# Retuned load and store pacing, a fifth output slot paid for by aliased start-up buffers, and a last tile that reuses the ordinary row path with a finer score copy

A Trainium2 kernel in raw Bass, reviewed for correctness before it was run.

## The reference

~~~python
import numpy as np
import jax
import jax.numpy as jnp
def _softmax(x, axis=-1):
    return jax.nn.softmax(x, axis=axis)
def _gelu(x):
    return jax.nn.gelu(x, approximate=True)
def _silu(x):
    return jax.nn.silu(x)
def _sigmoid(x):
    return jax.nn.sigmoid(x)
def _layernorm(x, axis=-1, eps=1e-05):
    m = jnp.mean(x, axis=axis, keepdims=True)
    v = jnp.var(x, axis=axis, keepdims=True)
    return (x - m) / jnp.sqrt(v + eps)
def _scatter_add(tgt, idx, src, axis=0):
    return tgt.at[idx].add(src)
def _segment_sum(src, seg, n):
    return jax.ops.segment_sum(src, seg, n)
kernel_name = 'mk_rec_standalone_d1_rec_r8_cd14e1'
def setup_inputs(seed: int=0):
    np.random.seed(seed)
    _w = jnp.asarray
    def _rec_inputs():
        import jax
        import jax.numpy as jnp
        _rk = jax.random.key(seed)
        r_F = -7.10856e-05 + 0.999911 * jax.random.normal(jax.random.fold_in(_rk, 1), (2048, 64, 128), jnp.float32)
        return r_F
    r_F = _rec_inputs()
    def _L0_rec_setup():
        import jax, jax.numpy as jnp
        import numpy as np
        B, NF, D = (1024, 64, 128)
        key = jax.random.key(seed)
        k1, k2, k3, k4 = jax.random.split(key, 4)
        F = jax.random.normal(k1, (B, NF, D), dtype=jnp.float32)
        W = jax.random.normal(k2, (NF, NF, D), dtype=jnp.float32) * 0.05
        K_w = jax.random.normal(k3, (D, D), dtype=jnp.float32) * (1.0 / np.sqrt(D))
        Q_w = jax.random.normal(k4, (D, D), dtype=jnp.float32) * (1.0 / np.sqrt(D))
        return {'F': F, 'W': W, 'K_w': K_w, 'Q_w': Q_w}
    _L0_rec_all = _L0_rec_setup()
    _L0_rec_in = {k: v for k, v in _L0_rec_all.items() if k in ('W', 'K_w', 'Q_w')}
    del _L0_rec_all
    return {'r_F': r_F, 'L0_rec_W': _L0_rec_in['W'], 'L0_rec_K_w': _L0_rec_in['K_w'], 'L0_rec_Q_w': _L0_rec_in['Q_w']}
def reference(r_F, L0_rec_W, L0_rec_K_w, L0_rec_Q_w):
    import jax
    import jax.numpy as jnp
    def _L0_rec_ref(F, W, K_w, Q_w):
        import jax, jax.numpy as jnp
        import numpy as np
        B, NF, D = (1024, 64, 128)
        Kf = jnp.einsum('bjd,ed->bje', F, K_w)
        S = jnp.einsum('bid,bjd->bij', F, Kf)
        out = jnp.einsum('bij,ijd->bid', S, W)
        out = out + jnp.einsum('bid,ed->bie', F, Q_w)
        return out
    y = _L0_rec_ref(r_F, L0_rec_W, L0_rec_K_w, L0_rec_Q_w)
    return y
_drawn_inputs = setup_inputs
def setup_inputs(seed=0):
    import zlib
    import numpy as np
    out = dict(_drawn_inputs(seed))
    spreads = {}
    factors = {}
    for name, (base, spread) in spreads.items():
        noise = np.random.default_rng([zlib.crc32(name.encode()), seed]).standard_normal(out[name].shape)
        drawn = base * np.exp(spread * noise) if base else spread * noise
        out[name] = jnp.asarray(drawn.astype(out[name].dtype))
    for name, factor in factors.items():
        out[name] = (out[name] * factor).astype(out[name].dtype)
    return out
~~~

## The kernel before

This version passed the check below.

~~~python
from contextlib import ExitStack
import concourse.bass as bass
from concourse import mybir
F32 = mybir.dt.float32
F32R = mybir.dt.float32r
ALU = mybir.AluOpType
COPY = mybir.ActivationFunctionType.Copy
P = 128
D = 128
N = 64
B = 2048
TILES = B // P
UNITS = 8
UB = P // UNITS
TOK = UB * N
KP = UB // 2
HALF = N // 2
IR = HALF // UNITS
BANK = 512
CK = BANK // (2 * N)
CHUNKS = UNITS * TOK // BANK
FIRST = 4
PIECES = FIRST * TOK // BANK
PAIRS = UNITS // 2
RING = 6
SPLIT = 3
OBUF = 4
WARM = 8
BOTH = [v for v in range(FIRST, TILES * UNITS) if v in (4, 5) or v >= UNITS and v % UNITS in (0, 4, 6)]
def build(nc, f_0, f_t, k_t, q_t, w, out):
    with ExitStack() as ctx:
        def sbuf(name, shape, dt=F32):
            return ctx.enter_context(nc.sbuf_tensor(name, shape, dt))
        def psum(name, shape):
            return ctx.enter_context(nc.psum_tensor(name, shape, F32))
        def sem(name):
            return ctx.enter_context(nc.semaphore(name))
        f_ring = sbuf("f_ring", [D, RING, 2, KP, 2, N])
        f_hi = sbuf("f_hi", [D, SPLIT, TOK], F32R)
        f_lo = sbuf("f_lo", [D, SPLIT, TOK], F32R)
        kf = sbuf("kf", [D, UNITS, KP, 2, N])
        s_t = sbuf("s_t", [P, HALF, P])
        w_sb = sbuf("w_sb", [P, HALF, D])
        q_out = sbuf("q_out", [D, 2, N, P])
        o_sb = sbuf("o_sb", [D, OBUF, 2, IR * P])
        k_raw = sbuf("k_raw", [D, D])
        q_raw = sbuf("q_raw", [D, D])
        k_hi = sbuf("k_hi", [D, D], F32R)
        k_lo = sbuf("k_lo", [D, D], F32R)
        q_hi = sbuf("q_hi", [D, D], F32R)
        q_lo = sbuf("q_lo", [D, D], F32R)
        zeros = sbuf("zeros", [D, BANK], F32R)
        ps = psum("ps", [P, 8, BANK])
        f_half = [sem(f"f_half{n}") for n in range(4)]
        f_first = [sem(f"f_first{n}") for n in range(PIECES)]
        f_in = [sem(f"f_in{n}") for n in range(RING)]
        k_in, q_in, w_in = sem("k_in"), sem("q_in"), sem("w_in")
        o_stored = [sem(f"o_stored{n}") for n in range(OBUF)]
        zeros_done = sem("zeros_done")
        khi_done, klo_done = sem("khi_done"), sem("klo_done")
        qhi_done, qlo_done = sem("qhi_done"), sem("qlo_done")
        fhi_first, fhi_dve, flo_first = sem("fhi_first"), sem("fhi_dve"), sem("flo_first")
        fhi_done, flo_done = sem("fhi_done"), sem("flo_done")
        k_done, kf_copied = sem("k_done"), sem("kf_copied")
        q_done, q_copied = sem("q_done"), sem("q_copied")
        s_done, s_copied, s_copied_act = sem("s_done"), sem("s_copied"), sem("s_copied_act")
        o_done, out_done = sem("o_done"), sem("out_done")
        def wait(eng, semaphore, count):
            if count > 0:
                eng.wait_ge(semaphore, count)
        def f_cols(c):
            return f_ring[:, c // 4, c // 2 % 2, c % 2 * CK:(c % 2 + 1) * CK, :, :].rearrange("d k h i -> d (k h i)")
        def f_half_cols(h):
            return f_ring[:, 0, 0, h * (CK // 2):(h + 1) * (CK // 2), :, :].rearrange("d k h i -> d (k h i)")
        def half_cols(h):
            return slice(h * (BANK // 2), (h + 1) * (BANK // 2))
        def piece_cols(c):
            return slice(c % 2 * BANK, (c % 2 + 1) * BANK)
        def f_unit(v):
            return f_ring[:, v // 2 % RING, v % 2, :, :, :].rearrange("d k h i -> d (k h i)")
        def f_loads(v):
            return v // 2 // RING + (1 if v // 2 % RING >= 2 else 0)
        def scores_of(p):
            return ps[:, 2 * p:2 * p + 2, :].rearrange("p e (k s m) -> p s m (e k)", k=KP, s=2)
        def same_cols(p):
            return slice(2 * p * KP, 2 * (p + 1) * KP)
        def cross_cols(p):
            return slice(N + 2 * p * KP, N + 2 * (p + 1) * KP)
        lower, upper = slice(0, N), slice(N, P)
        block = ctx.enter_context(nc.Block())
        @block.sync
        def _(sp):
            def load_half(h):
                sp.dma_start(f_half_cols(h), f_0[h // 2, :, half_cols(h % 2)]).then_inc(f_half[h], 16)
            def load_first(c):
                sp.dma_start(f_cols(c), f_0[c, :, :]).then_inc(f_first[c], 16)
            def load_f(p):
                sp.dma_start(f_ring[:, p % RING, :, :, :, :].rearrange("d u k h i -> d (u k h i)"),
                             f_t[p, :, :]).then_inc(f_in[p % RING], 16)
            def load_next(t, j):
                p = t * PAIRS + j + RING
                if p < TILES * PAIRS:
                    sp.wait_ge(s_done, t * UNITS + 2 * j + 2)
                    load_f(p)
            def store(t, k):
                n = t * UNITS + k
                sp.wait_ge(out_done, n + 1)
                sp.dma_start(out[t, k, :, :],
                             o_sb[:, n % OBUF, :, :].rearrange("d s n -> d (s n)")).then_inc(o_stored[n % OBUF], 16)
            load_half(0)
            load_half(2)
            load_half(3)
            for c in range(2, PIECES):
                load_first(c)
            for p in range(2, RING):
                load_f(p)
            sp.dma_start(w_sb[:, :, :].rearrange("j m d -> j (m d)"), w).then_inc(w_in, 16)
            for t in range(TILES):
                if t >= 1:
                    for k in range(4, 7):
                        store(t - 1, k)
                load_next(t, 0)
                if t >= 1:
                    store(t - 1, 7)
                for j in range(1, PAIRS):
                    load_next(t, j)
                for k in range(4):
                    store(t, k)
            for k in range(4, UNITS):
                store(TILES - 1, k)
            for n in range(OBUF):
                sp.wait_ge(o_stored[n], 16 * (TILES * UNITS // OBUF))
        @block.scalar
        def _(act):
            def split_half(h):
                act.wait_ge(f_half[h], 16)
                nc.scalar.activation(f_hi[:, 0, half_cols(h)], f_half_cols(h), COPY).then_inc(fhi_first, 1)
            def split_first(c):
                act.wait_ge(f_first[c], 16)
                wait(act, q_done, 2 * (c // 2 - SPLIT) + 2)
                nc.scalar.activation(f_hi[:, c // 2 % SPLIT, piece_cols(c)], f_cols(c), COPY).then_inc(fhi_first, 1)
            def split_f(v):
                if v >= TILES * UNITS:
                    return
                act.wait_ge(f_in[v // 2 % RING], 16 * f_loads(v))
                act.wait_ge(q_done, 2 * (v - SPLIT) + 2)
                nc.scalar.activation(f_hi[:, v % SPLIT, :], f_unit(v), COPY).then_inc(fhi_done, 1)
            def copy_kf(t, c):
                act.wait_ge(k_done, t * CHUNKS + c + 1)
                nc.scalar.activation(kf[:, c // 2, c % 2 * CK:(c % 2 + 1) * CK, :, :].rearrange("d k h i -> d (k h i)"),
                                     ps[:, 2 * c % 8, :], COPY).then_inc(kf_copied, 1)
            def copy_q(t, c):
                act.wait_ge(q_done, t * CHUNKS + c + 1)
                if c == 0:
                    wait(act, out_done, (t - 1) * UNITS)
                at = c * CK
                nc.scalar.activation(
                    q_out[:, t % 2, :, :].rearrange("d i (h b) -> d i h b", h=2)[:, :, :, at:at + CK],
                    ps[:, (2 * c + 1) % 8, :].rearrange("d (k h i) -> d i h k", k=CK, h=2),
                    COPY).then_inc(q_copied, 1)
            def copy_s(t, p):
                act.wait_ge(s_done, t * UNITS + 2 * p + 2)
                src, same, cross = scores_of(p), same_cols(p), cross_cols(p)
                nc.scalar.activation(s_t[:, :, same], src[:, 0, :, :], COPY)
                nc.scalar.activation(s_t[upper, :, cross], src[lower, 1, :, :], COPY)
                nc.scalar.activation(s_t[lower, :, cross], src[upper, 1, :, :], COPY).then_inc(s_copied_act, 1)
            act.dma_start(k_raw[:, :], k_t).then_inc(k_in, 16)
            act.dma_start(f_half_cols(1), f_0[0, :, half_cols(1)]).then_inc(f_half[1], 16)
            act.dma_start(q_raw[:, :], q_t).then_inc(q_in, 16)
            act.wait_ge(k_in, 16)
            nc.scalar.activation(k_hi[:, :], k_raw[:, :], COPY).then_inc(khi_done, 1)
            split_half(0)
            split_half(1)
            act.wait_ge(q_in, 16)
            nc.scalar.activation(q_hi[:, :], q_raw[:, :], COPY).then_inc(qhi_done, 1)
            split_half(2)
            split_half(3)
            copy_kf(0, 0)
            copy_q(0, 0)
            split_first(3)
            copy_kf(0, 1)
            copy_q(0, 1)
            copy_kf(0, 2)
            split_first(5)
            copy_q(0, 2)
            copy_kf(0, 3)
            copy_q(0, 3)
            split_first(7)
            for c in range(4, CHUNKS):
                copy_kf(0, c)
                copy_q(0, c)
                if c == 7:
                    split_f(6)
                if c == 9:
                    split_f(7)
                if c == 13:
                    split_f(9)
            split_f(10)
            for t in range(1, TILES):
                copy_s(t - 1, 1)
                copy_s(t - 1, 3)
                for c in range(CHUNKS):
                    copy_kf(t, c)
                    copy_q(t, c)
                    if c % 4 == 1:
                        split_f(t * UNITS + 3 + c // 2)
                split_f((t + 1) * UNITS + 2)
            copy_s(TILES - 1, 1)
            copy_s(TILES - 1, 3)
        @block.vector
        def _(dve):
            def low_half(h):
                dve.wait_ge(fhi_first, h + 1)
                nc.vector.tensor_tensor(f_lo[:, 0, half_cols(h)], f_half_cols(h), f_hi[:, 0, half_cols(h)].bitcast(F32),
                                        ALU.subtract).then_inc(flo_first, 1)
            def low_piece(c):
                slot, cols = c // 2 % SPLIT, piece_cols(c)
                nc.vector.tensor_tensor(f_lo[:, slot, cols], f_cols(c), f_hi[:, slot, cols].bitcast(F32),
                                        ALU.subtract).then_inc(flo_first, 1)
            def low_first(c):
                dve.wait_ge(fhi_first, (c + 7) // 2)
                low_piece(c)
            def both_first(c):
                dve.wait_ge(f_first[c], 16)
                wait(dve, q_done, 2 * (c // 2 - SPLIT) + 2)
                nc.vector.tensor_copy(f_hi[:, c // 2 % SPLIT, piece_cols(c)], f_cols(c)).then_inc(fhi_dve, 1)
                dve.wait_ge(fhi_dve, c // 2)
                low_piece(c)
            def low_unit(v):
                nc.vector.tensor_tensor(f_lo[:, v % SPLIT, :], f_unit(v), f_hi[:, v % SPLIT, :].bitcast(F32),
                                        ALU.subtract).then_inc(flo_done, 1)
            def low_f(v):
                if v >= TILES * UNITS:
                    return
                dve.wait_ge(fhi_done, sum(1 for x in range(FIRST, v + 1) if x not in BOTH))
                low_unit(v)
            def both_f(v):
                if v >= TILES * UNITS:
                    return
                dve.wait_ge(f_in[v // 2 % RING], 16 * f_loads(v))
                dve.wait_ge(q_done, 2 * (v - SPLIT) + 2)
                nc.vector.tensor_copy(f_hi[:, v % SPLIT, :], f_unit(v)).then_inc(fhi_dve, 1)
                dve.wait_ge(fhi_dve, 3 + sum(1 for x in BOTH if x <= v))
                low_unit(v)
            def copy_s(t, p):
                dve.wait_ge(s_done, t * UNITS + 2 * p + 2)
                src, same, cross = scores_of(p), same_cols(p), cross_cols(p)
                nc.vector.tensor_copy(s_t[:, :, same], src[:, 0, :, :])
                nc.vector.tensor_copy(s_t[upper, :, cross], src[lower, 1, :, :])
                nc.vector.tensor_copy(s_t[lower, :, cross], src[upper, 1, :, :]).then_inc(s_copied, 1)
            def sum_out(t, k):
                n = t * UNITS + k
                dve.wait_ge(o_done, n + 1)
                if k == 0:
                    dve.wait_ge(q_copied, (t + 1) * CHUNKS)
                wait(dve, o_stored[n % OBUF], n // OBUF * 16)
                bank = 2 * k % 8
                nc.vector.tensor_tensor(
                    o_sb[:, n % OBUF, :, :], ps[:, bank:bank + 2, :],
                    q_out[:, t % 2, :, :].rearrange("d (s m) b -> d s (m b)", s=2)[:, :, k * IR * P:(k + 1) * IR * P],
                    ALU.add).then_inc(out_done, 1)
            def sum_last(half, k):
                n = (TILES - 1) * UNITS + half * 4 + k
                dve.wait_ge(o_done, n + 1)
                if half == 0 and k == 0:
                    dve.wait_ge(q_copied, TILES * CHUNKS)
                dve.wait_ge(o_stored[n % OBUF], n // OBUF * 16)
                bank = 2 * k % 8
                nc.vector.tensor_tensor(
                    o_sb[:, n % OBUF, :, :].rearrange("d s (x b) -> d s x b", b=KP * 4),
                    ps[:, bank:bank + 2, :].rearrange("d s (x b) -> d s x b", b=KP * 4),
                    q_out[:, (TILES - 1) % 2, :, :].rearrange("d (s m) (h b) -> d s (m h) b", s=2, h=2)[
                        :, :, k * 4 * IR:(k + 1) * 4 * IR, half * KP * 4:(half + 1) * KP * 4],
                    ALU.add).then_inc(out_done, 1)
            nc.vector.memset(zeros[:, :].bitcast(F32), 0.0).then_inc(zeros_done, 1)
            dve.wait_ge(khi_done, 1)
            nc.vector.tensor_tensor(k_lo[:, :], k_raw[:, :], k_hi[:, :].bitcast(F32),
                                    ALU.subtract).then_inc(klo_done, 1)
            low_half(0)
            low_half(1)
            dve.wait_ge(qhi_done, 1)
            nc.vector.tensor_tensor(q_lo[:, :], q_raw[:, :], q_hi[:, :].bitcast(F32),
                                    ALU.subtract).then_inc(qlo_done, 1)
            low_half(2)
            low_half(3)
            for c in range(2, PIECES, 2):
                both_first(c)
                low_first(c + 1)
            both_f(4)
            both_f(5)
            low_f(6)
            low_f(7)
            both_f(8)
            low_f(9)
            for t in range(TILES):
                v = (t + 1) * UNITS
                copy_s(t, 0)
                low_f(v + 2)
                copy_s(t, 2)
                low_f(v + 3)
                both_f(v + 4)
                low_f(v + 5)
                both_f(v + 6)
                low_f(v + 7)
                both_f(v + 8)
                low_f(v + 9)
                if t < TILES - 1:
                    for k in range(UNITS):
                        sum_out(t, k)
            for half in range(2):
                for k in range(4):
                    sum_last(half, k)
        @block.tensor
        def _(pe):
            def three(dst, w_hi, w_lo, hi, lo):
                nc.tensor.matmul(dst, w_hi[:, :], hi, start=True, stop=False)
                nc.tensor.matmul(dst, w_hi[:, :], lo, start=False, stop=False)
                return nc.tensor.matmul(dst, w_lo[:, :], hi, start=False, stop=True)
            def k_product(c):
                three(ps[:, 2 * c % 8, :], k_hi, k_lo, f_hi[:, c // 2 % SPLIT, piece_cols(c)],
                      f_lo[:, c // 2 % SPLIT, piece_cols(c)]).then_inc(k_done, 1)
            def q_product(c):
                three(ps[:, (2 * c + 1) % 8, :], q_hi, q_lo, f_hi[:, c // 2 % SPLIT, piece_cols(c)],
                      f_lo[:, c // 2 % SPLIT, piece_cols(c)]).then_inc(q_done, 1)
            def k_halves(c):
                for h in range(2):
                    pe.wait_ge(flo_first, 2 * c + h + 1)
                    ins = three(ps[:, 2 * c, half_cols(h)], k_hi, k_lo, f_hi[:, 0, half_cols(2 * c + h)],
                                f_lo[:, 0, half_cols(2 * c + h)])
                ins.then_inc(k_done, 1)
            def project(t):
                for c in range(CHUNKS):
                    n = t * CHUNKS + c
                    if n < 2:
                        k_halves(n)
                        if n == 0:
                            pe.wait_ge(qlo_done, 1)
                        q_product(n)
                        continue
                    if n < PIECES:
                        pe.wait_ge(flo_first, n + 3)
                    elif n % 2 == 0:
                        pe.wait_ge(flo_done, n // 2 - FIRST + 1)
                    if c >= 4:
                        pe.wait_ge(kf_copied, n - 3)
                    elif t >= 1:
                        pe.wait_ge(s_copied_act if c % 2 else s_copied, (t - 1) * 2 + c // 2 + 1)
                    k_product(n)
                    if c >= 4:
                        pe.wait_ge(q_copied, n - 3)
                    q_product(n)
            def scores(t, e):
                v = t * UNITS + e
                for k in range(KP):
                    for h in range(2):
                        rows = f_ring[:, v // 2 % RING, v % 2, k, h, :].rearrange("d (s m) -> d s m", s=2)
                        if h:
                            rows = rows[:, ::-1, :]
                        ins = nc.tensor.matmul(ps[h * N:(h + 1) * N, e, k * N:(k + 1) * N],
                                               kf[:, e, k, h, :], rows, start=True, stop=True)
                ins.then_inc(s_done, 1)
            def scores_tile(t):
                for e in range(UNITS):
                    if t == 0:
                        pe.wait_ge(kf_copied, max(2 * e + 2, 13 + e // 2))
                        if e % 2:
                            pe.wait_ge(q_copied, 13 + e // 2)
                    elif e % 2 == 0:
                        pe.wait_ge(out_done, (t - 1) * UNITS + 5 + e // 2)
                    scores(t, e)
            def row_block(t, k):
                bank = 2 * k % 8
                for x in range(IR):
                    m = k * IR + x
                    for s in range(2):
                        half = slice(s * N, (s + 1) * N)
                        cols = s_t[half, m, :].rearrange("p (h b) -> p h b", h=2)
                        if s:
                            cols = cols[:, ::-1, :]
                        ins = nc.tensor.matmul(ps[:, bank + s, x * P:(x + 1) * P], w_sb[half, m, :], cols,
                                               start=True, stop=True)
                ins.then_inc(o_done, 1)
            def rows_tile(t):
                if t == 0:
                    pe.wait_ge(w_in, 16)
                for k in range(UNITS):
                    if k < 4:
                        pe.wait_ge(kf_copied, (t + 1) * CHUNKS + 13 + k)
                        pe.wait_ge(q_copied, (t + 1) * CHUNKS + 13 + k)
                    else:
                        pe.wait_ge(out_done, t * UNITS + k - 3)
                    row_block(t, k)
            def rows_last(part):
                t = TILES - 1
                for k in range(4):
                    if part == 0:
                        pe.wait_ge(s_copied_act if k % 2 else s_copied, t * 2 + k // 2 + 1)
                        if k == 0:
                            pe.wait_ge(s_copied_act, t * 2 + 1)
                    else:
                        pe.wait_ge(out_done, t * UNITS + k + 1)
                    bank = 2 * k % 8
                    for x in range(2 * IR):
                        m = k * 2 * IR + x
                        for s in range(2):
                            half = slice(s * N, (s + 1) * N)
                            cols = s_t[half, m, :].rearrange("p (h b) -> p h b", h=2)[
                                :, :, part * KP * 4:(part + 1) * KP * 4]
                            if s:
                                cols = cols[:, ::-1, :]
                            ins = nc.tensor.matmul(ps[:, bank + s, x * N:(x + 1) * N], w_sb[half, m, :], cols,
                                                   start=True, stop=True)
                    ins.then_inc(o_done, 1)
            pe.wait_ge(zeros_done, 1)
            for n in range(WARM):
                nc.tensor.matmul(ps[:, 0, :], zeros[:, :P], zeros[:, :], start=True, stop=True)
            pe.wait_ge(klo_done, 1)
            project(0)
            for t in range(TILES):
                scores_tile(t)
                if t < TILES - 1:
                    project(t + 1)
                    rows_tile(t)
            for part in range(2):
                rows_last(part)
def kernel(r_F, L0_rec_W, L0_rec_K_w, L0_rec_Q_w):
    import numpy as np
    import concourse.bacc as bacc
    from concourse.bass_utils import run_bass_kernel_spmd
    f = np.asarray(r_F).reshape(B // (2 * UB), 2 * TOK, D)
    arrays = {
        "f_0": np.ascontiguousarray(f[:2].reshape(PIECES, BANK, D).transpose(0, 2, 1)),
        "f_t": np.ascontiguousarray(f.transpose(0, 2, 1)),
        "k_t": np.ascontiguousarray(np.asarray(L0_rec_K_w).T),
        "q_t": np.ascontiguousarray(np.asarray(L0_rec_Q_w).T),
        "w": np.ascontiguousarray(np.asarray(L0_rec_W).reshape(2, HALF, N, D).transpose(0, 2, 1, 3)).reshape(P, HALF * D),
    }
    nc = bacc.Bacc("TRN2", target_bir_lowering=False, num_devices=1, dynamic_dma_scratch_size=1024)
    args = [nc.dram_tensor(n, a.shape, F32, kind="ExternalInput").ap() for n, a in arrays.items()]
    out = nc.dram_tensor("out", (TILES, UNITS, D, 2 * IR * P), F32, kind="ExternalOutput").ap()
    build(nc, *args, out)
    r = run_bass_kernel_spmd(nc, [arrays], core_ids=[0])
    o = np.asarray(r.results[0]["out"])
    o_most = o[:-1].reshape(TILES - 1, UNITS, D, 2, IR, 2, N).transpose(0, 6, 5, 3, 1, 4, 2).reshape(-1, N, D)
    o_last = o[-1].reshape(2, 4, D, 2, 2 * IR, 2, N // 2).transpose(0, 6, 5, 3, 1, 4, 2).reshape(-1, N, D)
    return np.ascontiguousarray(np.concatenate([o_most, o_last]))
~~~

## The change

The change gives the output ring a fifth slot. The SBUF for it comes from placing the raw K and Q weights in `s_t` and the warm-up zeros in `f_hi`, both of which are idle at the start. Ring loads are held until the next projection has advanced, and NOPs pace the projections from tile 2 on. The last tile drops its two-part row pass for the ordinary `rows_tile`. Its final score units are copied singly by both engines, and its first output block is stored in halves, to shorten the tail.

~~~diff
--- before.py
+++ after.py
@@ -23,10 +23,12 @@
 PIECES = FIRST * TOK // BANK
 PAIRS = UNITS // 2
 RING = 6
 SPLIT = 3
-OBUF = 4
+OBUF = 5
 WARM = 8
+NOPS = {2: 26}
+NOPS.update((t, 52) for t in range(3, TILES))
 BOTH = [v for v in range(FIRST, TILES * UNITS) if v in (4, 5) or v >= UNITS and v % UNITS in (0, 4, 6)]
 def build(nc, f_0, f_t, k_t, q_t, w, out):
     with ExitStack() as ctx:
         def sbuf(name, shape, dt=F32):
@@ -42,15 +44,14 @@
         s_t = sbuf("s_t", [P, HALF, P])
         w_sb = sbuf("w_sb", [P, HALF, D])
         q_out = sbuf("q_out", [D, 2, N, P])
         o_sb = sbuf("o_sb", [D, OBUF, 2, IR * P])
-        k_raw = sbuf("k_raw", [D, D])
-        q_raw = sbuf("q_raw", [D, D])
+        k_raw, q_raw = s_t[:, 0, :], s_t[:, 1, :]
         k_hi = sbuf("k_hi", [D, D], F32R)
         k_lo = sbuf("k_lo", [D, D], F32R)
         q_hi = sbuf("q_hi", [D, D], F32R)
         q_lo = sbuf("q_lo", [D, D], F32R)
-        zeros = sbuf("zeros", [D, BANK], F32R)
+        zeros = f_hi[:, 2, 0:BANK]
         ps = psum("ps", [P, 8, BANK])
         f_half = [sem(f"f_half{n}") for n in range(4)]
         f_first = [sem(f"f_first{n}") for n in range(PIECES)]
         f_in = [sem(f"f_in{n}") for n in range(RING)]
@@ -63,9 +64,9 @@
         fhi_done, flo_done = sem("fhi_done"), sem("flo_done")
         k_done, kf_copied = sem("k_done"), sem("kf_copied")
         q_done, q_copied = sem("q_done"), sem("q_copied")
         s_done, s_copied, s_copied_act = sem("s_done"), sem("s_copied"), sem("s_copied_act")
-        o_done, out_done = sem("o_done"), sem("out_done")
+        o_done, out_done, out_half = sem("o_done"), sem("out_done"), sem("out_half")
         def wait(eng, semaphore, count):
             if count > 0:
                 eng.wait_ge(semaphore, count)
         def f_cols(c):
@@ -85,8 +86,14 @@
         def same_cols(p):
             return slice(2 * p * KP, 2 * (p + 1) * KP)
         def cross_cols(p):
             return slice(N + 2 * p * KP, N + 2 * (p + 1) * KP)
+        def scores_of_unit(e):
+            return ps[:, e, :].rearrange("p (k s m) -> p s m k", k=KP, s=2)
+        def same_unit(e):
+            return slice(e * KP, (e + 1) * KP)
+        def cross_unit(e):
+            return slice(N + e * KP, N + (e + 1) * KP)
         lower, upper = slice(0, N), slice(N, P)
         block = ctx.enter_context(nc.Block())
         @block.sync
         def _(sp):
@@ -99,9 +106,13 @@
                              f_t[p, :, :]).then_inc(f_in[p % RING], 16)
             def load_next(t, j):
                 p = t * PAIRS + j + RING
                 if p < TILES * PAIRS:
-                    sp.wait_ge(s_done, t * UNITS + 2 * j + 2)
+                    if j == 0:
+                        sp.wait_ge(s_done, t * UNITS + 7)
+                    else:
+                        sp.wait_ge(s_done, t * UNITS + 2 * j + 2)
+                        sp.wait_ge(k_done, (t + 1) * CHUNKS + 4 * j - 2)
                     load_f(p)
             def store(t, k):
                 n = t * UNITS + k
                 sp.wait_ge(out_done, n + 1)
@@ -116,21 +127,26 @@
                 load_f(p)
             sp.dma_start(w_sb[:, :, :].rearrange("j m d -> j (m d)"), w).then_inc(w_in, 16)
             for t in range(TILES):
                 if t >= 1:
-                    for k in range(4, 7):
+                    for k in range(4, UNITS):
                         store(t - 1, k)
-                load_next(t, 0)
-                if t >= 1:
-                    store(t - 1, 7)
-                for j in range(1, PAIRS):
+                for j in range(PAIRS):
                     load_next(t, j)
-                for k in range(4):
-                    store(t, k)
-            for k in range(4, UNITS):
-                store(TILES - 1, k)
+                if t < TILES - 1:
+                    for k in range(4):
+                        store(t, k)
+            t = TILES - 1
+            slot = t * UNITS % OBUF
+            sp.wait_ge(out_half, 1)
+            sp.dma_start(out[t, 0, :, 0:IR * P], o_sb[:, slot, 0, :]).then_inc(o_stored[slot], 16)
+            sp.wait_ge(out_done, t * UNITS + 1)
+            sp.dma_start(out[t, 0, :, IR * P:2 * IR * P], o_sb[:, slot, 1, :]).then_inc(o_stored[slot], 16)
+            for k in range(1, UNITS):
+                store(t, k)
             for n in range(OBUF):
-                sp.wait_ge(o_stored[n], 16 * (TILES * UNITS // OBUF))
+                uses = len(range(n, TILES * UNITS, OBUF)) + (1 if n == slot else 0)
+                sp.wait_ge(o_stored[n], 16 * uses)
         @block.scalar
         def _(act):
             def split_half(h):
                 act.wait_ge(f_half[h], 16)
@@ -163,17 +179,17 @@
                 src, same, cross = scores_of(p), same_cols(p), cross_cols(p)
                 nc.scalar.activation(s_t[:, :, same], src[:, 0, :, :], COPY)
                 nc.scalar.activation(s_t[upper, :, cross], src[lower, 1, :, :], COPY)
                 nc.scalar.activation(s_t[lower, :, cross], src[upper, 1, :, :], COPY).then_inc(s_copied_act, 1)
-            act.dma_start(k_raw[:, :], k_t).then_inc(k_in, 16)
+            act.dma_start(k_raw, k_t).then_inc(k_in, 16)
             act.dma_start(f_half_cols(1), f_0[0, :, half_cols(1)]).then_inc(f_half[1], 16)
-            act.dma_start(q_raw[:, :], q_t).then_inc(q_in, 16)
+            act.dma_start(q_raw, q_t).then_inc(q_in, 16)
             act.wait_ge(k_in, 16)
-            nc.scalar.activation(k_hi[:, :], k_raw[:, :], COPY).then_inc(khi_done, 1)
+            nc.scalar.activation(k_hi[:, :], k_raw, COPY).then_inc(khi_done, 1)
             split_half(0)
             split_half(1)
             act.wait_ge(q_in, 16)
-            nc.scalar.activation(q_hi[:, :], q_raw[:, :], COPY).then_inc(qhi_done, 1)
+            nc.scalar.activation(q_hi[:, :], q_raw, COPY).then_inc(qhi_done, 1)
             split_half(2)
             split_half(3)
             copy_kf(0, 0)
             copy_q(0, 0)
@@ -204,10 +220,15 @@
                     copy_q(t, c)
                     if c % 4 == 1:
                         split_f(t * UNITS + 3 + c // 2)
                 split_f((t + 1) * UNITS + 2)
-            copy_s(TILES - 1, 1)
-            copy_s(TILES - 1, 3)
+            t, e = TILES - 1, UNITS - 1
+            copy_s(t, 1)
+            copy_s(t, 2)
+            act.wait_ge(s_done, t * UNITS + e + 1)
+            nc.scalar.activation(s_t[:, :, same_unit(e)], scores_of_unit(e)[:, 0, :, :], COPY)
+            nc.scalar.activation(s_t[upper, :, cross_unit(e)], scores_of_unit(e)[lower, 1, :, :],
+                                 COPY).then_inc(s_copied_act, 1)
         @block.vector
         def _(dve):
             def low_half(h):
                 dve.wait_ge(fhi_first, h + 1)
@@ -222,8 +243,10 @@
                 low_piece(c)
             def both_first(c):
                 dve.wait_ge(f_first[c], 16)
                 wait(dve, q_done, 2 * (c // 2 - SPLIT) + 2)
+                if c == 4:
+                    dve.wait_ge(k_done, 1)
                 nc.vector.tensor_copy(f_hi[:, c // 2 % SPLIT, piece_cols(c)], f_cols(c)).then_inc(fhi_dve, 1)
                 dve.wait_ge(fhi_dve, c // 2)
                 low_piece(c)
             def low_unit(v):
@@ -252,35 +275,30 @@
                 n = t * UNITS + k
                 dve.wait_ge(o_done, n + 1)
                 if k == 0:
                     dve.wait_ge(q_copied, (t + 1) * CHUNKS)
-                wait(dve, o_stored[n % OBUF], n // OBUF * 16)
+                again = 1 if n - OBUF == (TILES - 1) * UNITS else 0
+                wait(dve, o_stored[n % OBUF], (n // OBUF + again) * 16)
                 bank = 2 * k % 8
                 nc.vector.tensor_tensor(
                     o_sb[:, n % OBUF, :, :], ps[:, bank:bank + 2, :],
                     q_out[:, t % 2, :, :].rearrange("d (s m) b -> d s (m b)", s=2)[:, :, k * IR * P:(k + 1) * IR * P],
                     ALU.add).then_inc(out_done, 1)
-            def sum_last(half, k):
-                n = (TILES - 1) * UNITS + half * 4 + k
-                dve.wait_ge(o_done, n + 1)
-                if half == 0 and k == 0:
-                    dve.wait_ge(q_copied, TILES * CHUNKS)
-                dve.wait_ge(o_stored[n % OBUF], n // OBUF * 16)
-                bank = 2 * k % 8
-                nc.vector.tensor_tensor(
-                    o_sb[:, n % OBUF, :, :].rearrange("d s (x b) -> d s x b", b=KP * 4),
-                    ps[:, bank:bank + 2, :].rearrange("d s (x b) -> d s x b", b=KP * 4),
-                    q_out[:, (TILES - 1) % 2, :, :].rearrange("d (s m) (h b) -> d s (m h) b", s=2, h=2)[
-                        :, :, k * 4 * IR:(k + 1) * 4 * IR, half * KP * 4:(half + 1) * KP * 4],
-                    ALU.add).then_inc(out_done, 1)
-            nc.vector.memset(zeros[:, :].bitcast(F32), 0.0).then_inc(zeros_done, 1)
+            def half_sum(k, half):
+                t, bank = TILES - 1, 2 * k % 8
+                n = t * UNITS + k
+                return nc.vector.tensor_tensor(
+                    o_sb[:, n % OBUF, half, :], ps[:, bank + half, :],
+                    q_out[:, t % 2, half * HALF + k * IR:half * HALF + (k + 1) * IR, :].rearrange("d m b -> d (m b)"),
+                    ALU.add)
+            nc.vector.memset(zeros.bitcast(F32), 0.0).then_inc(zeros_done, 1)
             dve.wait_ge(khi_done, 1)
-            nc.vector.tensor_tensor(k_lo[:, :], k_raw[:, :], k_hi[:, :].bitcast(F32),
+            nc.vector.tensor_tensor(k_lo[:, :], k_raw, k_hi[:, :].bitcast(F32),
                                     ALU.subtract).then_inc(klo_done, 1)
             low_half(0)
             low_half(1)
             dve.wait_ge(qhi_done, 1)
-            nc.vector.tensor_tensor(q_lo[:, :], q_raw[:, :], q_hi[:, :].bitcast(F32),
+            nc.vector.tensor_tensor(q_lo[:, :], q_raw, q_hi[:, :].bitcast(F32),
                                     ALU.subtract).then_inc(qlo_done, 1)
             low_half(2)
             low_half(3)
             for c in range(2, PIECES, 2):
@@ -291,9 +309,9 @@
             low_f(6)
             low_f(7)
             both_f(8)
             low_f(9)
-            for t in range(TILES):
+            for t in range(TILES - 1):
                 v = (t + 1) * UNITS
                 copy_s(t, 0)
                 low_f(v + 2)
                 copy_s(t, 2)
@@ -303,14 +321,27 @@
                 both_f(v + 6)
                 low_f(v + 7)
                 both_f(v + 8)
                 low_f(v + 9)
-                if t < TILES - 1:
-                    for k in range(UNITS):
-                        sum_out(t, k)
-            for half in range(2):
-                for k in range(4):
-                    sum_last(half, k)
+                for k in range(UNITS):
+                    sum_out(t, k)
+            t = TILES - 1
+            copy_s(t, 0)
+            for e in (UNITS - 2, UNITS - 1):
+                dve.wait_ge(s_done, t * UNITS + e + 1)
+                src = scores_of_unit(e)
+                if e == UNITS - 2:
+                    nc.vector.tensor_copy(s_t[:, :, same_unit(e)], src[:, 0, :, :])
+                    nc.vector.tensor_copy(s_t[upper, :, cross_unit(e)], src[lower, 1, :, :])
+                nc.vector.tensor_copy(s_t[lower, :, cross_unit(e)], src[upper, 1, :, :]).then_inc(s_copied, 1)
+            n = t * UNITS
+            dve.wait_ge(o_done, n + 1)
+            dve.wait_ge(q_copied, TILES * CHUNKS)
+            dve.wait_ge(o_stored[n % OBUF], n // OBUF * 16)
+            half_sum(0, 0).then_inc(out_half, 1)
+            half_sum(0, 1).then_inc(out_done, 1)
+            for k in range(1, UNITS):
+                sum_out(t, k)
         @block.tensor
         def _(pe):
             def three(dst, w_hi, w_lo, hi, lo):
                 nc.tensor.matmul(dst, w_hi[:, :], hi, start=True, stop=False)
@@ -348,8 +379,10 @@
                     k_product(n)
                     if c >= 4:
                         pe.wait_ge(q_copied, n - 3)
                     q_product(n)
+                    for x in range(NOPS.get(t, 0) * c // CHUNKS, NOPS.get(t, 0) * (c + 1) // CHUNKS):
+                        pe.nop()
             def scores(t, e):
                 v = t * UNITS + e
                 for k in range(KP):
                     for h in range(2):
@@ -382,48 +415,28 @@
                 ins.then_inc(o_done, 1)
             def rows_tile(t):
                 if t == 0:
                     pe.wait_ge(w_in, 16)
+                if t == TILES - 1:
+                    pe.wait_ge(s_copied, 2 * t + 3)
+                    pe.wait_ge(s_copied_act, 2 * t + 3)
                 for k in range(UNITS):
-                    if k < 4:
+                    if k >= 4:
+                        pe.wait_ge(out_done, t * UNITS + k - 3)
+                    elif t < TILES - 1:
                         pe.wait_ge(kf_copied, (t + 1) * CHUNKS + 13 + k)
                         pe.wait_ge(q_copied, (t + 1) * CHUNKS + 13 + k)
-                    else:
-                        pe.wait_ge(out_done, t * UNITS + k - 3)
                     row_block(t, k)
-            def rows_last(part):
-                t = TILES - 1
-                for k in range(4):
-                    if part == 0:
-                        pe.wait_ge(s_copied_act if k % 2 else s_copied, t * 2 + k // 2 + 1)
-                        if k == 0:
-                            pe.wait_ge(s_copied_act, t * 2 + 1)
-                    else:
-                        pe.wait_ge(out_done, t * UNITS + k + 1)
-                    bank = 2 * k % 8
-                    for x in range(2 * IR):
-                        m = k * 2 * IR + x
-                        for s in range(2):
-                            half = slice(s * N, (s + 1) * N)
-                            cols = s_t[half, m, :].rearrange("p (h b) -> p h b", h=2)[
-                                :, :, part * KP * 4:(part + 1) * KP * 4]
-                            if s:
-                                cols = cols[:, ::-1, :]
-                            ins = nc.tensor.matmul(ps[:, bank + s, x * N:(x + 1) * N], w_sb[half, m, :], cols,
-                                                   start=True, stop=True)
-                    ins.then_inc(o_done, 1)
             pe.wait_ge(zeros_done, 1)
             for n in range(WARM):
-                nc.tensor.matmul(ps[:, 0, :], zeros[:, :P], zeros[:, :], start=True, stop=True)
+                nc.tensor.matmul(ps[:, 0, :], zeros[:, 0:P], zeros, start=True, stop=True)
             pe.wait_ge(klo_done, 1)
             project(0)
             for t in range(TILES):
                 scores_tile(t)
                 if t < TILES - 1:
                     project(t + 1)
-                    rows_tile(t)
-            for part in range(2):
-                rows_last(part)
+                rows_tile(t)
 def kernel(r_F, L0_rec_W, L0_rec_K_w, L0_rec_Q_w):
     import numpy as np
     import concourse.bacc as bacc
     from concourse.bass_utils import run_bass_kernel_spmd
@@ -439,8 +452,6 @@
     args = [nc.dram_tensor(n, a.shape, F32, kind="ExternalInput").ap() for n, a in arrays.items()]
     out = nc.dram_tensor("out", (TILES, UNITS, D, 2 * IR * P), F32, kind="ExternalOutput").ap()
     build(nc, *args, out)
     r = run_bass_kernel_spmd(nc, [arrays], core_ids=[0])
-    o = np.asarray(r.results[0]["out"])
-    o_most = o[:-1].reshape(TILES - 1, UNITS, D, 2, IR, 2, N).transpose(0, 6, 5, 3, 1, 4, 2).reshape(-1, N, D)
-    o_last = o[-1].reshape(2, 4, D, 2, 2 * IR, 2, N // 2).transpose(0, 6, 5, 3, 1, 4, 2).reshape(-1, N, D)
-    return np.ascontiguousarray(np.concatenate([o_most, o_last]))
+    o = np.asarray(r.results[0]["out"]).reshape(TILES, UNITS, D, 2, IR, 2, N)
+    return np.ascontiguousarray(o.transpose(0, 6, 5, 3, 1, 4, 2)).reshape(B, N, D)
~~~

## The check

The check is the build for the chip, then a run in the instruction-level simulator with its race detector on. The run must end, and the outputs must be finite and agree with the reference within bounds. The ways it can end:

A. it passes
B. a data race: two accesses to the same memory (SBUF, PSUM or DRAM) that nothing orders, a PSUM bank conflict among them
C. a semaphore race: a wait that different increments can meet, or an increment or clear that is not ordered with a wait and can change what the wait sees
D. deadlock or hang: instructions wait on each other for ever, whether the build finds the cycle, the simulator stops, or the run times out
E. NaN or inf turns up in an output or on the way
F. wrong values: finite, but they differ from the reference by more than the check allows
G. a read of memory that was never written or still holds another tile's data, or an access out of bounds
H. the build refuses the kernel: no space, an operand or instruction that the hardware rules do not allow, or a check of the builder such as low-precision accumulation
I. the chip stops the program with an error

## The review, before the run

**SBUF space.** Removing `k_raw`, `q_raw` and `zeros` frees 3072 bytes per partition, and the fifth `o_sb` slot adds 4096. The sum goes from 226304 to 227328. With a 1024-byte DMA scratch, 228352 of the 229376 bytes remain, so it fits.

**`k_raw`/`q_raw` inside `s_t`.** ACT reads them after `k_in`/`q_in`, and DVE reads them after `khi_done`/`qhi_done`. The first overwrites are the `copy_s(0, p)` calls, which wait on `s_done`. PE reaches that only after `klo_done` and `qlo_done`. Every read therefore precedes the reuse.

**`zeros` inside `f_hi[:, 2, 0:BANK]`.** The memset reaches PE through `zeros_done`. The first real writer of those columns is `both_first(4)`, which now has `dve.wait_ge(k_done, 1)`. That increment follows the eight warm matmuls on PE. `split_first(5)` writes columns 512 to 1023 only. The wait cannot hang, because `k_halves(0)` needs only `zeros_done`, `klo_done` and two low halves, all from work that DVE issued earlier.

**Ring loads.** Load `p = 4t+j+6` replaces pair `4t+j`. The waits still include at least `s_done >= 8t+2j+2`, and j = 0 asks for 8t+7. The added `k_done >= 16(t+1)+4j-2` asks for 2, 6 and 10 chunks of the next projection. Those need pairs up to 4t+4, 4t+5 and 4t+6, all loaded earlier. The last loads come at t = 14, where `project(15)` exists. There is no cycle.

**Output ring.** `sum_out(t, 4)` needs `store(t-1, 7)`, which SP issues before `load_next(t, 0)`. `sum_out(t, 5)` needs `store(t, 0)`, which sits behind `k_done` counts that PE passes before `rows_tile(t)`. For n = 120, slot 0 has had 24 stores, matching 384. The two half stores raise it to 416, and n = 125 waits (25+1)·16 = 416, so it needs both. The final waits are 27, 26, 26, 25 and 25 times 16, matching the stores.

**Last-tile counts.** `s_copied` reaches 30+1+2 = 33 and `s_copied_act` reaches 30+2+1 = 33. `rows_tile` waits for `2 * t + 3` = 33 on both. Units 0–1 and 6 go to DVE and units 2–5 to ACT. Unit 7 is split: ACT copies same and upper, DVE copies lower. The `s_t` destinations are disjoint and complete. `o_done` and `out_done` both end at 128. `row_block(4)` waits for `out_done` 121, which follows both half sums in DVE order.

**Layout.** `scores_of_unit` yields the same `e*KP + k` columns as `scores_of`. `half_sum` selects rows `half*32 + 4k`, matching the two halves in `sum_out`. The single host transpose equals the old `o_most` one. Matmul arithmetic is unchanged.

**NOPs.** They carry no semaphore and touch no memory. The remaining risk is only that the builder rejects `pe.nop()`.

**Least trusted place: PSUM bank 7 in the last tile.** After `s_done >= 128`, ACT runs `scores_of_unit(e)[:, 0, :, :]` over all 128 partitions. DVE runs `src[upper, 1, :, :]` over partitions 64–127 of the same bank. Nothing orders the two, and they probably start together. The old code always gave the two engines' `copy_s` calls different banks.

No byte is written, since both are reads, so an ordinary data-race rule that needs a writer does not fire. On silicon, the Trainium skill's "PSUM — Partial Sum Buffer" page counts two reads by different engines in one bank and quadrant as a collision. If the simulator enforces that rule, this is a B. A detector that looks for a write against another access lets it through, and PE's later write to bank 7 is ordered by both 33-waits. All other bank reuse is ordered through PE. The shared bank is a real hardware hazard, but it is the only suspicion no line closes.

Chances: A 62, B 26, C 2, D 2, E 1, F 1, G 1, H 4, I 1.

Forecast: A

## The result

The version failed with a data race.

~~~text
PsumBankConflict: PSUM bank conflict (core 0): Activation READ(ps) and the earlier DVE READ(ps) both use PSUM bank 7, partitions 64-95, and nothing orders them: the earlier instruction is DVE instruction #404 and engine Activation is only synchronized with DVE instructions through #397. Two engines may not access one 2048-byte PSUM bank within the same 32-partition quadrant at the same time, reads included and whether or not their bytes overlap (here partitions 64-127 on DVE and 0-127 on Activation): the bank is one single-ported RAM per partition and the hardware does not arbitrate. On trn2 the NEFF runs to completion and NRT reports TRAINIUM_NC_ERROR_TYPE_PSUM_COLLISION (NRT_EXEC_COMPLETED_WITH_ERR, code 1004), a colliding read can return corrupted data and a colliding Activation or DVE write is mostly dropped; measured for every pairing of a PE write, an Activation read or write and a DVE read or write in one block, clean across quadrants and across banks. Order the two with a semaphore wait, or put them on different banks. (neuron-cc's scheduler fences such pairs, in a pass concourse does not run; Tile serializes the accesses to each PSUM bank.)
Prior Instruction I-2835 : DVE TensorCopy wait:S[s_done]>=128 out=[dt.float32@s_t_set+120:[[4096, 64], [128, 32], [1, 8]]] in=[dt.float32@ps_set+265760:[[4096, 64], [1, 32], [64, 8]]]  update:S[s_copied]++1
Current Instruction I-1910 : ACT Activation wait:S[s_done]>=128 out=[dt.float32@s_t_set+56:[[4096, 128], [128, 32], [1, 8]]] in=[dt.float32@ps_set+3584:[[4096, 128], [1, 32], [64, 8]], 0, 1, 0] func=ActivationFunctionType.Copy 
~~~

## The repair

A later version passed the same check. Against the failing version:

~~~diff
--- before.py
+++ after.py
@@ -26,8 +26,6 @@
 SPLIT = 3
 OBUF = 5
 WARM = 8
-NOPS = {2: 26}
-NOPS.update((t, 52) for t in range(3, TILES))
 BOTH = [v for v in range(FIRST, TILES * UNITS) if v in (4, 5) or v >= UNITS and v % UNITS in (0, 4, 6)]
 def build(nc, f_0, f_t, k_t, q_t, w, out):
     with ExitStack() as ctx:
@@ -225,9 +223,10 @@
             copy_s(t, 1)
             copy_s(t, 2)
             act.wait_ge(s_done, t * UNITS + e + 1)
-            nc.scalar.activation(s_t[:, :, same_unit(e)], scores_of_unit(e)[:, 0, :, :], COPY)
-            nc.scalar.activation(s_t[upper, :, cross_unit(e)], scores_of_unit(e)[lower, 1, :, :],
-                                 COPY).then_inc(s_copied_act, 1)
+            src, same, cross = scores_of_unit(e), same_unit(e), cross_unit(e)
+            nc.scalar.activation(s_t[:, :, same], src[:, 0, :, :], COPY)
+            nc.scalar.activation(s_t[upper, :, cross], src[lower, 1, :, :], COPY)
+            nc.scalar.activation(s_t[lower, :, cross], src[upper, 1, :, :], COPY).then_inc(s_copied_act, 1)
         @block.vector
         def _(dve):
             def low_half(h):
@@ -326,13 +325,12 @@
                     sum_out(t, k)
             t = TILES - 1
             copy_s(t, 0)
-            for e in (UNITS - 2, UNITS - 1):
-                dve.wait_ge(s_done, t * UNITS + e + 1)
-                src = scores_of_unit(e)
-                if e == UNITS - 2:
-                    nc.vector.tensor_copy(s_t[:, :, same_unit(e)], src[:, 0, :, :])
-                    nc.vector.tensor_copy(s_t[upper, :, cross_unit(e)], src[lower, 1, :, :])
-                nc.vector.tensor_copy(s_t[lower, :, cross_unit(e)], src[upper, 1, :, :]).then_inc(s_copied, 1)
+            e = UNITS - 2
+            dve.wait_ge(s_done, t * UNITS + e + 1)
+            src, same, cross = scores_of_unit(e), same_unit(e), cross_unit(e)
+            nc.vector.tensor_copy(s_t[:, :, same], src[:, 0, :, :])
+            nc.vector.tensor_copy(s_t[upper, :, cross], src[lower, 1, :, :])
+            nc.vector.tensor_copy(s_t[lower, :, cross], src[upper, 1, :, :]).then_inc(s_copied, 1)
             n = t * UNITS
             dve.wait_ge(o_done, n + 1)
             dve.wait_ge(q_copied, TILES * CHUNKS)
@@ -380,8 +378,6 @@
                     if c >= 4:
                         pe.wait_ge(q_copied, n - 3)
                     q_product(n)
-                    for x in range(NOPS.get(t, 0) * c // CHUNKS, NOPS.get(t, 0) * (c + 1) // CHUNKS):
-                        pe.nop()
             def scores(t, e):
                 v = t * UNITS + e
                 for k in range(KP):
@@ -417,7 +413,7 @@
                 if t == 0:
                     pe.wait_ge(w_in, 16)
                 if t == TILES - 1:
-                    pe.wait_ge(s_copied, 2 * t + 3)
+                    pe.wait_ge(s_copied, 2 * t + 2)
                     pe.wait_ge(s_copied_act, 2 * t + 3)
                 for k in range(UNITS):
                     if k >= 4:
~~~

## Which parts matter

Each of these was run through the same check:

- the repair without its part at lines 29 to 30 (from `NOPS = {2: 26}`) of the failing version: passed the check
- only the part of the repair at lines 329 to 335 (from `for e in (UNITS - 2, UNITS - 1):`) of the failing version: deadlocked ("DeadlockException: Deadlock detected! / simulate(): machine quiescent with 5 timeline(s) still parked — deadlock: /   core 0 I-2836: parked on SemWait { wait: SyncWait { sync_type: semaphore, id: 143, ant_name: Some("o_done"), wait_mode: sem_ge_imm, wait_value: Some(121), wait_reg: None }, receive_overhead_ns: 11 }")
- the repair without its part at lines 228 to 230 (from `nc.scalar.activation(s_t[:, :, same_unit(e)], scores_of_unit(e)[:, 0, `) of the failing version: gave wrong values ("output 0 (2048, 64, 128): relative error 6.080e-02 (under 2e-2 is asked for); farthest at (2043, 28, 60): -6.087163925170898 for 23.16213035583496")
- the repair without its part at lines 420 to 420 (from `pe.wait_ge(s_copied, 2 * t + 3)`) of the failing version: deadlocked ("DeadlockException: Deadlock detected! / simulate(): machine quiescent with 5 timeline(s) still parked — deadlock: /   core 0 I-2837: parked on SemWait { wait: SyncWait { sync_type: semaphore, id: 143, ant_name: Some("o_done"), wait_mode: sem_ge_imm, wait_value: Some(121), wait_reg: None }, receive_overhead_ns: 11 }")
- only the part of the repair at lines 228 to 230 (from `nc.scalar.activation(s_t[:, :, same_unit(e)], scores_of_unit(e)[:, 0, `) of the failing version: failed with a data race, as before
- only the part of the repair at lines 383 to 384 (from `for x in range(NOPS.get(t, 0) * c // CHUNKS, NOPS.get(t, 0) * (c + 1) `) of the failing version: failed with a data race, as before

## Why

The fault is that two engines read PSUM bank 7 in the last tile with nothing ordering them. After tile 15's unit 7 scores, both engines wait on the same count, `s_done >= 128`. ACT then runs `nc.scalar.activation(s_t[:, :, same_unit(e)], scores_of_unit(e)[:, 0, :, :], COPY)`, which covers partitions 0–127 of `ps[:, 7, :]`. DVE runs the unit 7 turn of `nc.vector.tensor_copy(s_t[lower, :, cross_unit(e)], src[upper, 1, :, :])`, which covers partitions 64–127 of that bank.

The message's offsets confirm the pair. The DVE input `ps_set+265760` is 64·4096 + 3616, and 3616 = 7·512 + 32: partition 64, bank 7, the `s = 1` half. The ACT input `ps_set+3584` is 7·512: partition 0, bank 7. The outputs `s_t_set+120` and `+56` are `cross_unit(7)` and `same_unit(7)`.

The shared wait orders each read after PE's matmuls, not after the other read. The last DVE work ACT knows of comes through PE, which waits for `out_done` 120 before unit 6. After that increment DVE has three copies in `copy_s(15, 0)`, three for unit 6 and one for unit 7. If folded waits are not counted, that makes seven, matching #397 and #404.

ACT's second copy of unit 7 reads `lower`, other quadrants than DVE's read. The clash is with ACT's `same` copy alone. In the version before, the two engines' `copy_s` calls took separate pairs of banks.

**What removes it.** The repair gives unit 7 to ACT alone, so those scores in bank 7 have one reading engine. That is a cure: the second access is gone. Three parts go together.

- Lines 329–335 take unit 7 from DVE. They remove the conflicting read.
- Lines 228–230 add the lower cross copy to ACT. Without them the run gave wrong values. `s_t[lower, :, cross_unit(7)]` then still holds tile 14's scores, which feed odd batches with `i < 32` in the last unit. The reported point (2043, 28, 60) fits: 2043 − 1920 = 123 = 2·61 + 1, with 61 in 56–63, and 28 < 32. Added alone, they left the race.
- Line 420 lowers the wait from 33 to 32. DVE now gives 30 + 1 + 1 = 32 increments of `s_copied`.

With 33 kept, the runs deadlocked. In code order PE reaches `pe.wait_ge(s_copied, 2 * t + 3)` before `row_block(15, 0)`, whose last matmul brings `o_done` to 121. DVE makes its 32nd `s_copied` increment, then waits for `o_done` 121. PE waits for an increment that no instruction makes, and DVE waits for PE.

**What has nothing to do with it.** Removing the `pe.nop()` loop alone left the race. The repair with the `NOPS` constants kept, and the loop removed, passed. The fifth output slot, aliased buffers, changed load waits and half stores stay in the passing version.

The three parts with the NOP loop kept were not run. An alternative, making one engine wait for the other's read of bank 7, is also not run. The evidence does not show how long the two reads would overlap in time.

## On a chip

It could do harm on a chip whenever the two reads overlap in time. The Trainium skill's "PSUM — Partial Sum Buffer" page reports that a ScalarE read against a VectorE read on one bank and quadrant raises `PSUM_COLLISION`, ends with status 1004 and mostly returns wrong data. Nothing in the code keeps the two apart, but no hardware run of this kernel is shown.

## The review in hindsight

The review named the cause and chose another letter. It picked out bank 7 in the last tile, gave both instructions with their partitions, and wrote "Nothing orders the two". That was the fault in full.

The step that went wrong starts from "No byte is written, since both are reads, so an ordinary data-race rule that needs a writer does not fire." It was followed by "A detector that looks for a write against another access lets it through". Both hold for a detector that needs a writer; the fault was to rest the forecast on the check using such a detector, with no line to support that. The check's own outcome list counts a PSUM bank conflict among the data races, and the skill page the review cites includes reads against reads. An unordered pair on one bank and quadrant, closed by no line of code, should have settled on B instead of a 26 against 62 for passing.

"They probably start together" was not worked out either. The two engines have different work queued before unit 7, and the reported conflict rests on the missing order on one bank and quadrant, not on simultaneous starts.

The other findings hold up. The passing version keeps the SBUF aliases, the five output slots, the load waits and the 416 count for slot 0. The review's count of 33 increments was right for the failing version, and the deadlock runs show that PE depends on that count.

## What to carry to other kernels

When work on one PSUM bank is divided between ScalarE and VectorE, order the two by bank and 32-partition quadrant, reads included; a shared wait on the producer does not order the consumers. Disjoint bytes and the absence of a writer are no defence. When a piece of such work moves to the other engine, move the copy itself, adjust every wait on the old engine's count, and check that the new engine's increment comes after the moved copy: the runs above ended in stale values when the copy was left out and in a deadlock when the wait was.
